# A change to a kernel

A Trainium2 kernel in raw Bass. Each change is traced through the code before it is run; then its result is given, and at the end why.

## The inputs

From the reference program:

~~~python
kernel_name = 'mk_conv_seq_d2_conv_nchw256_r2_99af2b'
~~~

The reference program's inputs, by name, type and shape:

~~~text
x: float32 [16, 128, 32, 32]
L0_conv_conv_w: float32 [128, 128]
L0_conv_bn_gamma: float32 [128]
L0_conv_bn_beta: float32 [128]
L0_conv_convW_w: float32 [128, 256, 3, 3]
L0_conv_convW_b: float32 [128]
L0_conv_bnW_gamma: float32 [128]
L0_conv_bnW_beta: float32 [128]
L1_conv_W: float32 [128, 128]
L1_conv_b: float32 [128]
~~~

## The kernel

This version passes the check below. Parts that the changes do not touch are left out, as marked.

~~~python
import concourse.bass as bass
from concourse import mybir
from contextlib import ExitStack
def wavelet_conv_median_kernel(nc, x, w1_t, w3_t, w2_t, vectors, out):
    fp32 = mybir.dt.float32
    fp32r = mybir.dt.float32r
    ALU = mybir.AluOpType
    ACT = mybir.ActivationFunctionType
    IMAGES, CH, H, W = x.shape
    PIX = H * W
    HALF = PIX // 2
    BANDS = 4
    BAND = PIX // BANDS
    DIAG = BANDS - 1
    BANK = 512
    BH, BW = H // 2, W // 2
    KY = KX = 3
    PITCH = W + 1
    COLS = H * PITCH + 1
    ROWS = H + 1
    EPS = 1e-5
    LOW = -1.0e30
    PAIRS = IMAGES // 2
    R_HALF, X_HALF = 0, 1
    WARM_UP, KEEP_WARM = 8, 30
    FILLS = {n: 1 for n in range(6, 16)}
    PRE = (2, 3)
    SPLIT = tuple(range(4, IMAGES))
    BY_DVE = (0, 2)
    BY_POOL = tuple(n for n in range(IMAGES) if n not in BY_DVE)
    SUMMED = (1, 3, 7, 9, 12)
    OWN = [n for n in range(IMAGES) if n not in SUMMED]
    BN3_AT, FINISH_AT = 11, (15, 17, 19, 21, 23, 25, 27, 29)
    HALVED = (0, 1)
    UNITS = [(n, row, rows) for n in range(IMAGES)
             for row, rows in (((0, H // 2), (H // 2, H // 2)) if n in HALVED else ((0, H),))]
    PARTS_ALL = 2 * len(UNITS)
    def last_unit(n):
        return max(u for u, unit in enumerate(UNITS) if unit[0] == n)
    x_img = x.rearrange("n c h w -> c n (h w)")
    out_img = out.rearrange("n c h w -> c n (h w)")
    ctx = ExitStack()
    with ctx:
        def sb(name, shape, dt=fp32):
            return ctx.enter_context(nc.sbuf_tensor(name, shape, dt))
        def sem(name):
            return ctx.enter_context(nc.semaphore(name))
        def at(ap, off, dims):
            return bass.AP(ap.tensor, ap.offset + off, [list(ap.ap[0])] + [list(d) for d in dims])
        y = sb("y", [CH, (IMAGES * ROWS + 1) * W])
        z = sb("z", [CH, IMAGES, PIX])
        raw_place = sb("raw_place", [CH, PIX])
        xu03 = [sb(f"xu03_{k}", [CH, PIX]) for k in range(2)]
        ru12 = [sb(f"ru12_{k}", [CH, PIX]) for k in range(2)]
        ru03 = [sb(f"ru03_{k}", [CH, PIX]) for k in range(2)]
        x_hi, x_lo = (sb(n, [CH, PIX], fp32r) for n in ("x_hi", "x_lo"))
        taps_hi, taps_lo = (sb(n, [CH, 2 * KY * CH], fp32r) for n in ("taps_hi", "taps_lo"))
        UP = BW + 1
        ODD = H * UP
        eo = sb("eo", [CH, 2 * H * UP + 1])
        wt = sb("wt", [CH, 2 * KY * KX * CH])
        v1 = sb("v1", [CH, 2 * KY * CH])
        w1 = sb("w1", [CH, CH])
        w2 = sb("w2", [CH, CH])
        p_kept = [sb(f"p_kept{k}", [CH, BANK]) for k in range(2)]
        sorted_cols = sb("sorted_cols", [CH, 3 * COLS])
        col_lo, col_mid, col_hi = (sorted_cols[:, k * COLS:(k + 1) * COLS] for k in range(3))
        odd_rows = [sorted_cols[:, k * HALF:(k + 1) * HALF] for k in range(2)]
        outer_taps = sorted_cols[:, PIX:PIX + 2 * KY * CH]
# ... lines 70 to 85 left out
        zeros = sb("zeros", [CH, CH], mybir.dt.bfloat16)
        zero_cols = at(zeros[:, :], 0, [[0, BANK // CH], [1, CH]])
        singles = sb("singles", [CH, 19])
        (abs_g3, neg_abs_g3, signed_b, beta_bias2, y_total, sq_total, mean3, off3, neg_off3, sq_eps3, var3, sd3, r3, newton3,
         scale3, neg_scale3, shift3, shift3_bias2, mid3) = (singles[:, k:k + 1] for k in range(19))
        conv_ps = ctx.enter_context(nc.psum_tensor("conv_ps", [CH, 2, PIX], fp32))
        one_ps = ctx.enter_context(nc.psum_tensor("one_ps", [CH, 2, PIX], fp32))
        tmp1, tmp2 = one_ps[:, 0, :], one_ps[:, 1, :]
        x_in = [sem(f"x_in{n}") for n in range(IMAGES)]
        raw_in = [sem(f"raw_in{k}") for k in range(2)]
        hi_taps_made = sem("hi_taps_made")
        lo_taps_made = sem("lo_taps_made")
        x_hi_made = sem("x_hi_made")
        x_lo_made = sem("x_lo_made")
        vec_in = sem("vec_in")
        w1_in = sem("w1_in")
        w2_in = sem("w2_in")
        w3_in = [sem(f"w3_in{k}") for k in range(2)]
        pads_set = sem("pads_set")
        w1_halved = sem("w1_halved")
        xu12_by_dve = sem("xu12_by_dve")
        xu12_by_pool = sem("xu12_by_pool")
        z_made = sem("z_made")
        odd_kept = sem("odd_kept")
        bands_made = sem("bands_made")
# ... lines 111 to 128 left out
        ru12_made = sem("ru12_made")
# ... lines 130 to 133 left out
        xu03_made = sem("xu03_made")
        x_edges_made = sem("x_edges_made")
        p_done = sem("p_done")
        q_done = sem("q_done")
        p_copied = sem("p_copied")
        seeded = sem("seeded")
        y_done = sem("y_done")
# ... lines 141 to 157 left out
        out_ready = sem("out_ready")
        out_sent = sem("out_sent")
        def slot(n):
            first = n * (ROWS * W) + W
            return y[:, first:first + PIX]
        def zslot(n):
            return z[:, n, :]
        def even_rows(ap):
            return at(ap, 0, [[HALF, 2], [2 * BW, BH], [1, BW]])
        def other_rows(ap):
            return at(ap, BW, [[HALF, 2], [2 * BW, BH], [1, BW]])
        def raw(n):
            return ru03[1] if n == 1 else raw_place
        def fl(t):
            return t.bitcast(fp32)
        def mid_taps(half):
            return at(wt[:, :], (half * KY * KX + 1) * CH, [[KX * CH, KY], [1, CH]])
        def tap_part(t, b):
            return at(t[:, :], b * KY * CH, [[CH, KY], [1, CH]])
        def whole_taps(b):
            return at(v1[:, :], X_HALF * KY * CH, [[CH, KY], [1, CH]]) if b == 0 else mid_taps(X_HALF)
        def wait_xu12(engine, n):
            if n in BY_DVE:
                engine.wait_ge(xu12_by_dve, BY_DVE.index(n) + 1)
            else:
                engine.wait_ge(xu12_by_pool, BY_POOL.index(n) + 1)
        def make_xu12(v, n):
            e, o = at(zslot(n), 0, [[2, HALF]]), at(zslot(n), 1, [[2, HALF]])
            v.tensor_tensor(slot(n)[:, 0:HALF], e, o, ALU.add)
            return v.tensor_tensor(slot(n)[:, HALF:PIX], e, o, ALU.subtract)
        def make_ru12(v, n):
            a_v = at(zslot(n), 0, [[HALF, 2], [BW, BH], [1, BW]])
            h_d = at(zslot(n), BAND, [[HALF, 2], [BW, BH], [1, BW]])
            v.tensor_tensor(even_rows(ru12[n % 2][:, :]), a_v, h_d, ALU.add)
            return v.tensor_tensor(other_rows(ru12[n % 2][:, :]), a_v, h_d, ALU.subtract)
        block = ctx.enter_context(nc.Block())
        @block.sync
        def _(sp):
            sp.dma_start(w1[:, :], w1_t).then_inc(w1_in, 16)
            w3_cols = w3_t.rearrange("c t o -> c (t o)")
            for n in range(IMAGES):
                sp.dma_start(zslot(n), x_img[:, n, :]).then_inc(x_in[n], 16)
                if n == 5:
                    sp.dma_start(vec[:, :], vectors).then_inc(vec_in, 16)
                if n in (5, 9):
                    half = X_HALF if n == 5 else R_HALF
                    cols = slice(half * KY * KX * CH, (half + 1) * KY * KX * CH)
                    sp.dma_start(wt[:, cols], w3_cols[:, cols]).then_inc(w3_in[half], 16)
            sp.dma_start(w2[:, :], w2_t).then_inc(w2_in, 16)
            for n in range(IMAGES):
                if n >= 2:
                    sp.wait_ge(raw_in[n % 2], 16 * (n // 2))
                    sp.wait_ge(xu03_made, n if n > 2 else 1)
                    sp.wait_ge(x_edges_made, n if n > 2 else 1)
                sp.dma_start(raw(n)[:, :], x_img[:, n, :]).then_inc(raw_in[n % 2], 16)
            for n in range(IMAGES - 1):
                if n in SUMMED:
                    sp.wait_ge(out_by_pool, SUMMED.index(n) + 1)
                else:
                    sp.wait_ge(out_ready, OWN.index(n) + 1)
                sp.dma_start(out_img[:, n, :], slot(n)).then_inc(out_sent, 16)
            for part in range(2):
                sp.wait_ge(out_ready, len(OWN) + part)
                half = slice(part * HALF, (part + 1) * HALF)
                sp.dma_start(out_img[:, IMAGES - 1, half], slot(IMAGES - 1)[:, half]).then_inc(out_sent, 16)
            sp.wait_ge(out_sent, 16 * (IMAGES + 1))
        @block.gpsimd
        def _(pool):
            G = nc.gpsimd
            G.memset(at(y[:, :], 0, [[ROWS * W, IMAGES + 1], [1, W]]), LOW)
            G.memset(at(eo[:, :], BW, [[UP, H]]), 0.0)
            G.memset(at(eo[:, :], ODD, [[UP, H]]), 0.0).then_inc(pads_set, 1)
            def mix_taps(half, count):
                pool.wait_ge(w3_in[half], 16)
                row = [[KX * CH, KY], [1, CH]]
                left, mid, right = (at(wt[:, :], (half * KY * KX + kx) * CH, row) for kx in range(KX))
                dense = [[CH, KY], [1, CH]]
                outer = at(outer_taps, half * KY * CH, dense)
                G.tensor_tensor(outer, left, right, ALU.add).then_inc(outer_summed, 1)
                pool.wait_ge(outer_summed, count)
                G.tensor_tensor(at(v1[:, :], half * KY * CH, dense), mid, outer, ALU.add).then_inc(v1_mixed, 1)
                pool.wait_ge(v1_mixed, count)
                return G.tensor_tensor(mid, mid, outer, ALU.subtract)
            for n in BY_POOL:
                pool.wait_ge(x_in[n], 16)
                make_xu12(G, n).then_inc(xu12_by_pool, 1)
                if n == min(FILLS) - 1:
                    mix_taps(X_HALF, 1).then_inc(x_taps_mixed, 1)
            mix_taps(R_HALF, 2).then_inc(taps_mixed, 1)
            def make_xu03(n):
                k = n % 2
                pool.wait_ge(raw_in[k], 16 * (n // 2 + 1))
                if n >= 2:
                    pool.wait_ge(y_done, 2 * (last_unit(n - 2) + 1))
                r = raw(n)[:, :]
                G.tensor_tensor(at(xu03[k][:, :], 1, [[BW, H], [1, BW - 1]]), at(r, 1, [[W, H], [2, BW - 1]]),
                                at(r, 3, [[W, H], [2, BW - 1]]), ALU.subtract)
                G.tensor_tensor(at(xu03[k][:, :], HALF, [[BW, H], [1, BW - 1]]), at(r, 2, [[W, H], [2, BW - 1]]),
                                at(r, 0, [[W, H], [2, BW - 1]]), ALU.subtract).then_inc(xu03_made, 1)
            def make_ru03(n):
                k = n % 2
                pool.wait_ge(ru12_made, n + 1)
                u1, u2 = (at(ru12[k][:, :], off, [[BW, H], [1, BW]]) for off in (0, HALF))
                even = at(eo[:, :], 0, [[UP, H], [1, BW]])
                right = at(eo[:, :], 1, [[UP, H], [1, BW]])
                left = at(eo[:, :], ODD, [[UP, H], [1, BW]])
                odd = at(eo[:, :], ODD + 1, [[UP, H], [1, BW]])
                if n > 0:
                    pool.wait_ge(ru03_made, n)
                G.tensor_tensor(even, u1, u2, ALU.add)
                G.tensor_tensor(odd, u1, u2, ALU.subtract).then_inc(eo_made, 1)
                pool.wait_ge(eo_made, n + 1)
                if n >= 2:
                    pool.wait_ge(rows_read, last_unit(n - 2) + 1)
                G.tensor_tensor(at(ru03[k][:, :], 0, [[BW, H], [1, BW]]), left, odd, ALU.subtract)
                G.tensor_tensor(at(ru03[k][:, :], HALF, [[BW, H], [1, BW]]), right, even, ALU.subtract).then_inc(ru03_made, 1)
            def make_lo(n):
                pool.wait_ge(x_hi_made, SPLIT.index(n) + 1)
                G.tensor_tensor(x_lo[:, :], slot(n), fl(x_hi[:, :]), ALU.subtract).then_inc(x_lo_made, 1)
            pool.wait_ge(pads_set, 1)
            for n in range(2):
                make_xu03(n)
            pool.wait_ge(x_edges_made, 2)
            for n in range(2):
                make_ru03(n)
            for b in range(2):
                pool.wait_ge(hi_taps_made, b + 1)
                G.tensor_tensor(tap_part(taps_lo, b), whole_taps(b), tap_part(fl(taps_hi), b), ALU.subtract).then_inc(lo_taps_made, 1)
            for n in range(2, IMAGES):
                if n > 3:
                    pool.wait_ge(mids_read, last_unit(n - 3) + 1)
                pool.wait_ge(bands_normed, n + 1)
                pool.wait_ge(q_done, last_unit(n - 2) + 1)
                pool.wait_ge(ru03_made, n - 1)
                make_ru12(G, n).then_inc(ru12_made, 1)
                if n in SPLIT:
                    make_lo(n)
                make_ru03(n)
                make_xu03(n)
            def map_x1(n):
                G.tensor_scalar(slot(n), slot(n), scale3[:, :], shift3_bias2[:, :], ALU.mult, ALU.add).then_inc(x1_by_pool, 1)
            pool.wait_ge(bn3_ready, 1)
            def corners_of_halves(n, count):
                for b in range(2):
                    pool.wait_ge(half_normed, count + b)
                    G.memset(at(zslot(n), b * (H - 1) * W, [[W - 1, 2]]), 0.0).then_inc(half_ready, 1)
            corners_of_halves(0, 1)
            map_x1(0)
            for n in range(1, IMAGES - 1):
                pool.wait_ge(med_normed, n)
                G.memset(at(zslot(n), 0, [[(H - 1) * W, 2], [W - 1, 2]]), 0.0).then_inc(med_ready, 1)
                if n in OWN:
                    map_x1(n)
                if n - 3 in SUMMED:
                    pool.wait_ge(x1_by_act, SUMMED.index(n - 3) + 1)
                    pool.wait_ge(mix_kept, SUMMED.index(n - 3) + 1)
                    G.tensor_tensor(slot(n - 3), slot(n - 3), zslot(n - 3), ALU.add).then_inc(out_by_pool, 1)
            map_x1(IMAGES - 1)
            if IMAGES - 4 in SUMMED:
                pool.wait_ge(x1_by_act, len(SUMMED))
                pool.wait_ge(mix_kept, len(SUMMED))
                G.tensor_tensor(slot(IMAGES - 4), slot(IMAGES - 4), zslot(IMAGES - 4), ALU.add).then_inc(out_by_pool, 1)
            corners_of_halves(IMAGES - 1, 3)
        @block.tensor
        def _(pe):
            def bank(u, b):
                return conv_ps[:, u % 2, b * BANK:(b + 1) * BANK]
            def through_w1(n):
                wait_xu12(pe, n)
                if n >= 2:
                    pe.wait_ge(bands_made, n - 1)
                for b in range(2):
                    mm = nc.tensor.matmul(one_ps[:, n % 2, b * BANK:(b + 1) * BANK], w1[:, :],
                                          slot(n)[:, b * BANK:(b + 1) * BANK], start=True, stop=True)
                mm.then_inc(z_made, 1)
            def taps(half, kx, ky):
                if kx is None:
                    return v1[:, (half * KY + ky) * CH:(half * KY + ky + 1) * CH]
                col = (half * KY * KX + ky * KX + kx) * CH
                return wt[:, col:col + CH]
            KY_ORDER = (1, 0, 2)
            def product(u, b, half, kx, plane, ky, start=False, stop=False, onto=False):
                n, row, rows = UNITS[u]
                dy = ky - 1
                r0, r1 = max(row, -dy), min(row + rows, H - dy)
                return nc.tensor.matmul(bank(u, b)[:, (r0 - row) * BW:(r1 - row) * BW], taps(half, kx, ky),
                                        plane[:, (r0 + dy) * BW:(r1 + dy) * BW], start=start, stop=stop, skip_group_check=onto)
            def planes(pair_of_planes):
                return pair_of_planes[:, 0:HALF], pair_of_planes[:, HALF:PIX]
            def pq_of_x(u, b, ky):
                plane = planes(slot(UNITS[u][0]))[b]
                product(u, b, X_HALF, (None, 1)[b], plane, ky, start=ky == KY_ORDER[0])
            def split_products(u, b, part, parts_taps, start=False, stop=False):
                for ky in KY_ORDER:
                    dy = ky - 1
                    r0, r1 = max(0, -dy), min(H, H - dy)
                    col = (b * KY + ky) * CH
                    mm = nc.tensor.matmul(bank(u, b)[:, r0 * BW:r1 * BW], parts_taps[:, col:col + CH],
                                          part[:, b * HALF + (r0 + dy) * BW:b * HALF + (r1 + dy) * BW],
                                          start=start and ky == KY_ORDER[0], stop=stop and ky == KY_ORDER[-1])
                return mm
            def split_pq(u, b, done):
                n = UNITS[u][0]
                pe.wait_ge(x_hi_made, SPLIT.index(n) + 1)
                split_products(u, b, x_hi, taps_hi, start=True)
                if n == SPLIT[0]:
                    pe.wait_ge(lo_taps_made, b + 1)
                split_products(u, b, x_hi, taps_lo)
                if b == 0:
                    pe.wait_ge(ru12_made, n + 1)
                for ky in KY_ORDER:
                    product(u, b, R_HALF, (None, 1)[b], planes(ru12[n % 2][:, :])[b], ky)
                pe.wait_ge(x_lo_made, SPLIT.index(n) + 1)
                split_products(u, b, x_lo, taps_hi, stop=True).then_inc(done, 1)
            def pq_of_r(u, b, done):
                plane = planes(ru12[UNITS[u][0] % 2][:, :])[b]
                onto = UNITS[u][0] in PRE
                for ky in KY_ORDER:
                    mm = product(u, b, R_HALF, (None, 1)[b], plane, ky, stop=ky == KY_ORDER[-1] and not onto, onto=onto)
                mm.then_inc(done, 1)
            def fill_bank(u, b):
                rest = slice(UNITS[u][2] * BW, BANK)
                nc.tensor.matmul(bank(u, b)[:, rest], zeros[:, :], at(zeros[:, :], 0, [[0, (BANK - UNITS[u][2] * BW) // CH], [1, CH]]),
                                 start=False, stop=False, skip_group_check=True)
            def pq(u):
                for b, done in enumerate((p_done, q_done)):
                    pe.wait_ge(squares_summed, 2 * (u - 2) + b + 1)
                    if UNITS[u][0] in SPLIT:
                        split_pq(u, b, done)
                        continue
                    if UNITS[u][0] in PRE:
                        pe.wait_ge(pre_put, 2 * PRE.index(UNITS[u][0]) + b + 1)
                    else:
                        for ky in KY_ORDER:
                            pq_of_x(u, b, ky)
                    if u + 2 < len(UNITS) and UNITS[u + 2][0] in PRE and UNITS[u][2] < H:
                        fill_bank(u, b)
                    if b == 0:
                        pe.wait_ge(ru12_made, UNITS[u][0] + 1)
                    pq_of_r(u, b, done)
            def outputs(u):
                n = UNITS[u][0]
                pe.wait_ge(seeded, u + 1)
                pe.wait_ge(xu03_made, n + 1)
                pe.wait_ge(x_edges_made, n + 1)
                for b in range(2):
                    for ky in KY_ORDER:
                        product(u, b, X_HALF, (0, 2)[b], planes(xu03[n % 2][:, :])[b], ky, onto=True)
                    if b == 0:
                        pe.wait_ge(ru03_made, n + 1)
                    for ky in KY_ORDER:
                        mm = product(u, b, R_HALF, (0, 2)[b], planes(ru03[n % 2][:, :])[b], ky, onto=True)
                    mm.then_inc(y_done, 1)
            pe.wait_ge(warm, 1)
            for _ in range(WARM_UP):
                nc.tensor.matmul(conv_ps[:, 0, 0:BANK], zeros[:, :], zero_cols, start=True, stop=True)
            pe.wait_ge(w1_halved, 1)
            early = [(u, b, ky) for u in range(2) for b in range(2) for ky in KY_ORDER]
            for n in range(IMAGES):
                through_w1(n)
                if n == min(FILLS):
                    pe.wait_ge(taps_halved, 2)
                for _ in range(FILLS.get(n, 0)):
                    pq_of_x(*early.pop(0))
            for u, b, ky in early:
                pq_of_x(u, b, ky)
            for i, n in enumerate(PRE):
                pe.wait_ge(bands_made, IMAGES - 1 + i)
                for b in range(2):
                    for ky in KY_ORDER:
                        dy = ky - 1
                        r0, r1 = max(0, -dy), min(H, H - dy)
                        mm = nc.tensor.matmul(one_ps[:, i, b * BANK + r0 * BW:b * BANK + r1 * BW], taps(X_HALF, (None, 1)[b], ky),
                                              planes(slot(n))[b][:, (r0 + dy) * BW:(r1 + dy) * BW],
                                              start=ky == KY_ORDER[0], stop=ky == KY_ORDER[-1])
                mm.then_inc(pre_done, 1)
            pe.wait_ge(taps_mixed, 1)
            pe.wait_ge(first_sums_made, 1)
            pq_of_r(0, 0, p_done)
            pe.wait_ge(ru12_made, 1)
            pq_of_r(0, 1, q_done)
            for b, done in enumerate((p_done, q_done)):
# ... lines 440 to 445 left out
            def mix(n, k):
                if 0 < n < IMAGES - 1:
                    pe.wait_ge(med_ready, n)
                for b in range(2):
                    if n in (0, IMAGES - 1):
                        pe.wait_ge(half_ready, (1 if n == 0 else 3) + b)
                    half = slice(b * BANK, (b + 1) * BANK)
                    mm = nc.tensor.matmul(conv_ps[:, k, half], w2[:, :], zslot(n)[:, half], start=True, stop=True)
                    if b == 1 or n == IMAGES - 1:
                        mm.then_inc(mix_done, 1)
            other = len(UNITS) % 2
            pe.wait_ge(squares_summed, PARTS_ALL - 2)
# ... lines 458 to 470 left out
        def _(act):
            S = nc.scalar
            act.wait_ge(w1_in, 16)
            S.mul(w1[:, :], w1[:, :], 0.5).then_inc(w1_halved, 1)
            def keep_odd(n):
                act.wait_ge(z_made, n + 1)
                if n >= 2:
                    act.wait_ge(bands_made, n - 1)
                S.activation(at(odd_rows[n % 2], 0, [[BAND, 2], [BW, BH], [1, BW]]), other_rows(one_ps[:, n % 2, :]),
                             ACT.Identity).then_inc(odd_kept, 1)
            def diag_sums(src, shape, group, first=False):
                total, squares = (t[:, group:group + 1] for t in (diag_sum, diag_sq))
                if not first:
                    act.wait_ge(diag_summed, 2 * group)
                S.activation(at(unread, 0, shape), src, ACT.Identity, accum_out=total).then_inc(diag_summed, 1)
                if first:
                    act.wait_ge(diag_summed, 1)
                    S.mul(diag_neg_shift[:, :], total, -1.0 / (2 * BAND)).then_inc(diag_shift_set, 1)
                    act.wait_ge(diag_shift_set, 1)
                S.activation(at(unread, HALF, shape), src, ACT.Square, bias=diag_neg_shift[:, :], accum_out=squares).then_inc(diag_summed, 1)
            def pair_diag_sums(p):
                act.wait_ge(bands_made, 2 * p + 2)
                two = z[:, 2 * p:2 * p + 2, :].rearrange("c a q -> c (a q)")
                diag_sums(at(two, DIAG * BAND, [[PIX, 2], [1, BAND]]), [[BAND, 2], [1, BAND]], p, p == 0)
            for n in range(IMAGES):
                keep_odd(n)
                if n == min(FILLS) - 1:
                    act.wait_ge(x_taps_mixed, 1)
                    mid = at(wt[:, :], (X_HALF * KY * KX + 1) * CH, [[KX * CH, KY], [1, CH]])
                    S.mul(v1[:, X_HALF * KY * CH:2 * KY * CH], v1[:, X_HALF * KY * CH:2 * KY * CH], 0.5).then_inc(taps_halved, 1)
                    S.mul(mid, mid, 0.5).then_inc(taps_halved, 1)
                if n >= 3 and n % 2:
                    pair_diag_sums((n - 3) // 2)
            for i in range(2):
                n = IMAGES - 2 + i
                act.wait_ge(bands_made, n + 1)
                diag_sums(z[:, n, DIAG * BAND:PIX], [[1, BAND]], PAIRS - 1 + i)
            def norm_bands(n):
                for b in range(BANDS):
                    band = zslot(n)[:, b * BAND:(b + 1) * BAND]
                    ins = S.activation(band, band, ACT.Relu, bias=bn1[:, 5, b:b + 1], scale=bn1[:, 4, b:b + 1])
                    if n == 0 and b == 1:
                        ins.then_inc(first_pair_normed, 1)
                ins.then_inc(bands_normed, 1)
            def x_edges(n):
                k = n % 2
                act.wait_ge(raw_in[k], 16 * (n // 2 + 1))
                if n >= 2:
                    act.wait_ge(y_done, 2 * (last_unit(n - 2) + 1))
                S.mul(at(xu03[k][:, :], 0, [[HALF + BW - 1, 2], [BW, H]]), at(raw(n)[:, :], 1, [[W - 3, 2], [W, H]]),
                      -1.0).then_inc(x_edges_made, 1)
            def round_x(n):
                if n != SPLIT[0]:
                    act.wait_ge(q_done, last_unit(SPLIT[SPLIT.index(n) - 1]) + 1)
                S.activation(x_hi[:, :], slot(n), ACT.Identity).then_inc(x_hi_made, 1)
            act.wait_ge(var1_ready, 1)
            S.sqrt(bn1[:, 1, :], bn1[:, 0, :]).then_inc(sd1_ready, 1)
            for n in range(2):
                x_edges(n)
            act.wait_ge(taps_halved, 2)
            for b in range(2):
                S.activation(tap_part(taps_hi, b), whole_taps(b), ACT.Identity).then_inc(hi_taps_made, 1)
            act.wait_ge(bn1_ready, 1)
            for n in range(2):
                norm_bands(n)
            def keep_p(u):
                cols = UNITS[u][2] * BW
                act.wait_ge(p_done, u + 1)
                if u >= 2:
                    act.wait_ge(seeded, u - 1)
                S.activation(p_kept[u % 2][:, 0:cols], conv_ps[:, u % 2, 0:cols], ACT.Identity).then_inc(p_copied, 1)
            def keep_y(u, b):
                n, row, rows = UNITS[u]
                part, cols = 2 * u + b, rows * BW
                src = conv_ps[:, u % 2, b * BANK:b * BANK + cols]
                act.wait_ge(y_done, part + 1)
                S.activation(at(slot(n), row * W + b, [[2, cols]]), src, ACT.Identity, scale=sgn[:, :],
                             accum_out=y_sum[:, part:part + 1]).then_inc(y_kept, 1)
                if part == 0:
                    act.wait_ge(y_kept, 1)
                    S.mul(neg_shift[:, :], y_sum[:, 0:1], -1.0 / cols).then_inc(shift_set, 1)
                    act.wait_ge(shift_set, 1)
                S.activation(src, src, ACT.Square, bias=neg_shift[:, :], scale=sgn[:, :],
                             accum_out=y_sq[:, part:part + 1]).then_inc(squares_summed, 1)
            act.wait_ge(sgn_ready, 1)
            for u in range(2):
                keep_p(u)
            for i, n in enumerate(PRE):
                act.wait_ge(pre_done, i + 1)
                S.activation(slot(n), one_ps[:, i, :], ACT.Identity).then_inc(pre_kept, 1)
            norm_bands(2)
            def put_early(u, b):
                n = UNITS[u][0]
                act.wait_ge(pre_kept, PRE.index(n) + 1)
                act.wait_ge(squares_summed, 2 * (u - 2) + b + 1)
                S.activation(conv_ps[:, u % 2, b * BANK:(b + 1) * BANK], slot(n)[:, b * BANK:(b + 1) * BANK],
                             ACT.Identity).then_inc(pre_put, 1)
            for u in range(len(UNITS)):
                n, row, rows = UNITS[u]
                for b in range(2):
                    keep_y(u, b)
                    if u + 2 < len(UNITS) and UNITS[u + 2][0] in PRE:
                        put_early(u + 2, b)
                if u + 2 < len(UNITS):
                    keep_p(u + 2)
                if u == last_unit(n):
                    if n + 2 < IMAGES:
                        x_edges(n + 2)
                    if n + 3 < IMAGES:
                        norm_bands(n + 3)
                if u + 2 < len(UNITS) and UNITS[u + 2][0] + 1 in SPLIT and u + 2 == last_unit(UNITS[u + 2][0]) and u > 1:
                    round_x(UNITS[u + 2][0] + 1)
            act.wait_ge(var3_ready, 1)
            S.sqrt(sd3[:, :], var3[:, :]).then_inc(sd3_ready, 1)
            act.wait_ge(bn3_ready, 1)
            def norm_median(n):
                act.wait_ge(med_made, n + 1)
                if n in (0, IMAGES - 1):
                    for b in range(2):
                        half = z[:, n, b * BANK:(b + 1) * BANK]
                        S.activation(half, half, ACT.Relu, bias=shift3[:, :], scale=scale3[:, :]).then_inc(half_normed, 1)
                    return
                S.activation(zslot(n), zslot(n), ACT.Relu, bias=shift3[:, :], scale=scale3[:, :]).then_inc(med_normed, 1)
            for n in range(IMAGES):
                norm_median(n)
                if n in SUMMED:
                    S.activation(slot(n), slot(n), ACT.Relu, bias=shift3[:, :], scale=scale3[:, :]).then_inc(x1_by_act, 1)
                if n - 2 in SUMMED:
                    act.wait_ge(mix_done, n - 1)
                    S.activation(zslot(n - 2), conv_ps[:, n % 2, :], ACT.Identity, bias=cb2).then_inc(mix_kept, 1)
        @block.vector
        def _(dve):
            count = [0]
            def after(back=0):
                dve.wait_ge(dve_done, count[0] - back)
            def step(ins):
                count[0] += 1
                ins.then_inc(dve_done, 1)
            def chain(*args, op):
                step(op(*args))
                after()
            V = nc.vector
            V.memset(zeros[:, :], 0.0).then_inc(warm, 1)
            def split_x(n):
                dve.wait_ge(x_in[n], 16)
                make_xu12(V, n).then_inc(xu12_by_dve, 1)
            def bands(n):
                dve.wait_ge(odd_kept, n + 1)
                even = even_rows(one_ps[:, n % 2, :])
                odd = at(odd_rows[n % 2], 0, [[BAND, 2], [BW, BH], [1, BW]])
                V.tensor_tensor(at(zslot(n), 0, [[HALF, 2], [BW, BH], [1, BW]]), even, odd, ALU.add)
                V.tensor_tensor(at(zslot(n), BAND, [[HALF, 2], [BW, BH], [1, BW]]), even, odd, ALU.subtract).then_inc(bands_made, 1)
            def pair_stats(p, b):
                dve.wait_ge(bands_made, 2 * p + 2)
                two = z[:, 2 * p:2 * p + 2, :].rearrange("c a q -> c (a q)")
                step(V.bn_stats(stats1[:, b, p, :], at(two, b * BAND, [[PIX, 2], [1, BAND]])))
            def image_stats(n, group):
                dve.wait_ge(bands_made, n + 1)
                for b in range(DIAG):
                    step(V.bn_stats(stats1[:, b, group, :], z[:, n, b * BAND:(b + 1) * BAND]))
# ... lines 631 to 648 left out
            def aggregate(b):
                step(V.bn_aggr(mv1[:, b, :], stats1[:, b, :, :].rearrange("c a s -> c (a s)")))
# ... lines 651 to 691 left out
            def seed_even(u):
                cols = UNITS[u][2] * BW
                p_bank, q_bank = (conv_ps[:, u % 2, b * BANK:b * BANK + cols] for b in range(2))
                dve.wait_ge(p_copied, u + 1)
                dve.wait_ge(q_done, u + 1)
                V.tensor_tensor(p_bank, p_kept[u % 2][:, 0:cols], q_bank, ALU.add)
            def seed_odd(u):
                cols = UNITS[u][2] * BW
                q_bank = conv_ps[:, u % 2, BANK:BANK + cols]
                V.tensor_tensor(q_bank, p_kept[u % 2][:, 0:cols], q_bank, ALU.subtract).then_inc(seeded, 1)
            def median(n, kept, pair0=0, pairs=BH, step=step, early=None, late=None):
                r0, nr = 2 * pair0, 2 * pairs
                first = n * (ROWS * W) + r0 * W
                top = y[:, first:first + (nr + 2) * W]
                dve.wait_ge(y_kept, kept)
                even = at(top, W, [[2 * W, pairs], [1, W]])
                odd = at(top, 2 * W, [[2 * W, pairs], [1, W]])
                third = at(top, 0, [[2 * W, pairs], [3 * W, 2], [1, W]])
                def sorted_rows(off):
                    return at(tmp1, off, [[W, pairs], [1, W]])
                def twice(off):
                    return at(tmp1, off, [[W, pairs], [0, 2], [1, W]])
                def cols(t):
                    return at(t, r0 * PITCH + 1, [[2 * PITCH, pairs], [PITCH, 2], [1, W]])
                def highs():
                    return at(zslot(n), r0 * W, [[W, nr], [1, W]])
                step(V.tensor_tensor(sorted_rows(0), even, odd, ALU.min))
                V.tensor_tensor(sorted_rows(HALF), even, odd, ALU.max).then_inc(rows_read, 1)
                after()
                step(V.tensor_tensor(cols(col_mid), twice(0), third, ALU.max))
                if n > 0:
                    dve.wait_ge(med_made, n)
                step(V.tensor_tensor(cols(col_lo), twice(0), third, ALU.min))
                dve.wait_ge(rows_read, kept // 2)
                step(V.tensor_tensor(cols(col_hi), twice(HALF), third, ALU.max))
                after(2)
                step(V.tensor_tensor(cols(col_mid), twice(HALF), cols(col_mid), ALU.min))
                def pair(t, k):
                    return at(t, r0 * PITCH + 1 + k, [[PITCH, nr], [2, BW]])
                def outer(t):
                    return at(t, r0 * PITCH, [[PITCH, nr], [2, BW], [3, 2]])
                def both(off):
                    return at(tmp1, off, [[BW, nr], [1, BW], [0, 2]])
                def padded(t):
                    return at(t, r0 * PITCH + 1, [[PITCH, nr], [2, BW], [1, 2]])
                def body(t):
                    return at(t, r0 * PITCH + 1, [[PITCH, nr], [1, W]])
                p1 = at(tmp1, 0, [[BW, nr], [1, BW]])
                p2 = at(tmp1, HALF, [[BW, nr], [1, BW]])
                dense3 = at(tmp2, 0, [[W, nr], [2, BW], [1, 2]])
                dense = at(tmp2, 0, [[W, nr], [1, W]])
                after(2)
                step(V.tensor_tensor(p1, pair(col_lo, 0), pair(col_lo, 1), ALU.max))
                after(1)
                step(V.tensor_tensor(p2, pair(col_hi, 0), pair(col_hi, 1), ALU.min))
                after(1)
                step(V.tensor_tensor(dense3, both(0), outer(col_lo), ALU.max))
                after(1)
                step(V.tensor_tensor(at(zslot(n), r0 * W, [[W, nr], [2, BW], [1, 2]]), both(HALF), outer(col_hi), ALU.min))
                after(1)
                step(V.tensor_tensor(p1, pair(col_mid, 0), pair(col_mid, 1), ALU.min))
                after(1)
                V.tensor_tensor(p2, pair(col_mid, 0), pair(col_mid, 1), ALU.max).then_inc(mids_read, 1)
                if early is not None:
                    seed_even(early)
                    seed_odd(early)
                after(1)
                step(V.tensor_tensor(body(col_lo), dense, highs(), ALU.min))
                dve.wait_ge(mids_read, kept // 2)
                step(V.tensor_tensor(padded(col_hi), both(HALF), outer(col_mid), ALU.min))
                after(1)
# ... lines 763 to 780 left out
            EARLY, LATE = {}, {}
# ... lines 782 to 784 left out
            def medians(pieces, step=step):
                for n, pair0, pairs, u in pieces:
                    ins = median(n, 2 * (u + 1), pair0, pairs, step, EARLY.get(u), LATE.get(u))
                    if pair0 + pairs == BH:
                        ins.then_inc(med_made, 1)
                    else:
                        step(ins)
# ... lines 792 to 802 left out
            def second_batch_norm():
                dve.wait_ge(squares_summed, PARTS_ALL)
                N = IMAGES * PIX
# ... lines 806 to 827 left out
            def finish(n, first=0, count=PIX, part=0):
                dve.wait_ge(x1_by_pool, OWN.index(n) + 1)
                dve.wait_ge(mix_done, n + 1 + part)
                v = slot(n)[:, first:first + count]
                V.scalar_tensor_tensor(v, v, cb2, conv_ps[:, n % 2, first:first + count], ALU.max, ALU.add).then_inc(out_ready, 1)
# ... lines 833 to 836 left out
            def step_and_more(ins):
                step(ins)
                done[0] += 1
                if done[0] in place:
                    place.pop(done[0])()
# ... lines 842 to 848 left out
def kernel(**inputs):
# ... lines 850 to 866 left out
    aps = [nc.dram_tensor(k, v.shape, mybir.dt.from_np(v.dtype), kind="ExternalInput").ap() for k, v in arrays.items()]
    shape = arrays["x"].shape
    out = nc.dram_tensor("out", shape, mybir.dt.float32, kind="ExternalOutput").ap()
# ... lines 870 to 873 left out
~~~

## The check

Each version is built for the chip and then run in the instruction-level simulator with its race detector on. The run must end, and the outputs must be finite and agree with the reference within bounds. A version can fail by a data race, a semaphore race, a deadlock, NaN or inf, wrong values, a read of memory that it has not written, or a refusal by the build. The simulator fills memory that was never written with NaN and refuses most reads of bytes that still belong to an earlier tile.

## Change 1, to the kernel above

~~~diff
--- before.py
+++ after.py
@@ -26,6 +26,7 @@
     FILLS = {n: 1 for n in range(6, 16)}
     PRE = (2, 3)
     SPLIT = tuple(range(4, IMAGES))
+    SPLIT0 = tuple(range(4, IMAGES))
     BY_DVE = (0, 2)
     BY_POOL = tuple(n for n in range(IMAGES) if n not in BY_DVE)
     SUMMED = (1, 3, 7, 9, 12)
@@ -49,11 +50,12 @@
             return bass.AP(ap.tensor, ap.offset + off, [list(ap.ap[0])] + [list(d) for d in dims])
         y = sb("y", [CH, (IMAGES * ROWS + 1) * W])
         z = sb("z", [CH, IMAGES, PIX])
-        raw_place = sb("raw_place", [CH, PIX])
         xu03 = [sb(f"xu03_{k}", [CH, PIX]) for k in range(2)]
         ru12 = [sb(f"ru12_{k}", [CH, PIX]) for k in range(2)]
         ru03 = [sb(f"ru03_{k}", [CH, PIX]) for k in range(2)]
         x_hi, x_lo = (sb(n, [CH, PIX], fp32r) for n in ("x_hi", "x_lo"))
+        u0_hi, u0_lo = x_hi[:, 0:HALF], x_lo[:, 0:HALF]
+        w0_hi, w0_lo = (sb(n, [CH, KY * CH], fp32r) for n in ("w0_hi", "w0_lo"))
         taps_hi, taps_lo = (sb(n, [CH, 2 * KY * CH], fp32r) for n in ("taps_hi", "taps_lo"))
         UP = BW + 1
         ODD = H * UP
@@ -95,6 +97,11 @@
         raw_in = [sem(f"raw_in{k}") for k in range(2)]
         hi_taps_made = sem("hi_taps_made")
         lo_taps_made = sem("lo_taps_made")
+        w0_hi_made = sem("w0_hi_made")
+        w0_lo_made = sem("w0_lo_made")
+        u0_hi_made = sem("u0_hi_made")
+        u0_lo_made = sem("u0_lo_made")
+        highs_read = sem("highs_read")
         x_hi_made = sem("x_hi_made")
         x_lo_made = sem("x_lo_made")
         vec_in = sem("vec_in")
@@ -167,7 +174,11 @@
         def other_rows(ap):
             return at(ap, BW, [[HALF, 2], [2 * BW, BH], [1, BW]])
         def raw(n):
-            return ru03[1] if n == 1 else raw_place
+            return ru03[n][:, :] if n < 2 else zslot(n)
+        def outer_left_taps():
+            return at(wt[:, :], X_HALF * KY * KX * CH, [[KX * CH, KY], [1, CH]])
+        def w0_part(t):
+            return at(t[:, :], 0, [[CH, KY], [1, CH]])
         def fl(t):
             return t.bitcast(fp32)
         def mid_taps(half):
@@ -207,9 +218,8 @@
             for n in range(IMAGES):
                 if n >= 2:
                     sp.wait_ge(raw_in[n % 2], 16 * (n // 2))
-                    sp.wait_ge(xu03_made, n if n > 2 else 1)
-                    sp.wait_ge(x_edges_made, n if n > 2 else 1)
-                sp.dma_start(raw(n)[:, :], x_img[:, n, :]).then_inc(raw_in[n % 2], 16)
+                    sp.wait_ge(ru12_made, n + 1)
+                sp.dma_start(raw(n), x_img[:, n, :]).then_inc(raw_in[n % 2], 16)
             for n in range(IMAGES - 1):
                 if n in SUMMED:
                     sp.wait_ge(out_by_pool, SUMMED.index(n) + 1)
@@ -249,23 +259,25 @@
                 pool.wait_ge(raw_in[k], 16 * (n // 2 + 1))
                 if n >= 2:
                     pool.wait_ge(y_done, 2 * (last_unit(n - 2) + 1))
-                r = raw(n)[:, :]
+                r = raw(n)
                 G.tensor_tensor(at(xu03[k][:, :], 1, [[BW, H], [1, BW - 1]]), at(r, 1, [[W, H], [2, BW - 1]]),
                                 at(r, 3, [[W, H], [2, BW - 1]]), ALU.subtract)
                 G.tensor_tensor(at(xu03[k][:, :], HALF, [[BW, H], [1, BW - 1]]), at(r, 2, [[W, H], [2, BW - 1]]),
                                 at(r, 0, [[W, H], [2, BW - 1]]), ALU.subtract).then_inc(xu03_made, 1)
-            def make_ru03(n):
+            even = at(eo[:, :], 0, [[UP, H], [1, BW]])
+            right = at(eo[:, :], 1, [[UP, H], [1, BW]])
+            left = at(eo[:, :], ODD, [[UP, H], [1, BW]])
+            odd = at(eo[:, :], ODD + 1, [[UP, H], [1, BW]])
+            def make_eo(n):
                 k = n % 2
                 pool.wait_ge(ru12_made, n + 1)
                 u1, u2 = (at(ru12[k][:, :], off, [[BW, H], [1, BW]]) for off in (0, HALF))
-                even = at(eo[:, :], 0, [[UP, H], [1, BW]])
-                right = at(eo[:, :], 1, [[UP, H], [1, BW]])
-                left = at(eo[:, :], ODD, [[UP, H], [1, BW]])
-                odd = at(eo[:, :], ODD + 1, [[UP, H], [1, BW]])
                 if n > 0:
                     pool.wait_ge(ru03_made, n)
                 G.tensor_tensor(even, u1, u2, ALU.add)
                 G.tensor_tensor(odd, u1, u2, ALU.subtract).then_inc(eo_made, 1)
+            def make_ru03(n):
+                k = n % 2
                 pool.wait_ge(eo_made, n + 1)
                 if n >= 2:
                     pool.wait_ge(rows_read, last_unit(n - 2) + 1)
@@ -274,15 +286,22 @@
             def make_lo(n):
                 pool.wait_ge(x_hi_made, SPLIT.index(n) + 1)
                 G.tensor_tensor(x_lo[:, :], slot(n), fl(x_hi[:, :]), ALU.subtract).then_inc(x_lo_made, 1)
+            def make_u0_lo(n):
+                pool.wait_ge(highs_read, last_unit(n - 1) + 1)
+                pool.wait_ge(u0_hi_made, SPLIT0.index(n) + 1)
+                G.tensor_tensor(u0_lo, xu03[n % 2][:, 0:HALF], fl(u0_hi), ALU.subtract).then_inc(u0_lo_made, 1)
             pool.wait_ge(pads_set, 1)
             for n in range(2):
                 make_xu03(n)
             pool.wait_ge(x_edges_made, 2)
             for n in range(2):
+                make_eo(n)
                 make_ru03(n)
             for b in range(2):
                 pool.wait_ge(hi_taps_made, b + 1)
                 G.tensor_tensor(tap_part(taps_lo, b), whole_taps(b), tap_part(fl(taps_hi), b), ALU.subtract).then_inc(lo_taps_made, 1)
+            pool.wait_ge(w0_hi_made, 1)
+            G.tensor_tensor(w0_part(w0_lo), outer_left_taps(), w0_part(fl(w0_hi)), ALU.subtract).then_inc(w0_lo_made, 1)
             for n in range(2, IMAGES):
                 if n > 3:
                     pool.wait_ge(mids_read, last_unit(n - 3) + 1)
@@ -290,10 +309,14 @@
                 pool.wait_ge(q_done, last_unit(n - 2) + 1)
                 pool.wait_ge(ru03_made, n - 1)
                 make_ru12(G, n).then_inc(ru12_made, 1)
+                make_eo(n)
                 if n in SPLIT:
                     make_lo(n)
                 make_ru03(n)
                 make_xu03(n)
+                if n - 1 in SPLIT0:
+                    make_u0_lo(n - 1)
+            make_u0_lo(IMAGES - 1)
             def map_x1(n):
                 G.tensor_scalar(slot(n), slot(n), scale3[:, :], shift3_bias2[:, :], ALU.mult, ALU.add).then_inc(x1_by_pool, 1)
             pool.wait_ge(bn3_ready, 1)
@@ -395,18 +418,37 @@
                     if b == 0:
                         pe.wait_ge(ru12_made, UNITS[u][0] + 1)
                     pq_of_r(u, b, done)
+            def u0_products(u, part, parts_taps):
+                n, row, rows = UNITS[u]
+                for ky in KY_ORDER:
+                    dy = ky - 1
+                    r0, r1 = max(row, -dy), min(row + rows, H - dy)
+                    mm = nc.tensor.matmul(bank(u, 0)[:, (r0 - row) * BW:(r1 - row) * BW], parts_taps[:, ky * CH:(ky + 1) * CH],
+                                          part[:, (r0 + dy) * BW:(r1 + dy) * BW], start=False, stop=False, skip_group_check=True)
+                return mm
             def outputs(u):
                 n = UNITS[u][0]
                 pe.wait_ge(seeded, u + 1)
                 pe.wait_ge(xu03_made, n + 1)
                 pe.wait_ge(x_edges_made, n + 1)
                 for b in range(2):
-                    for ky in KY_ORDER:
-                        product(u, b, X_HALF, (0, 2)[b], planes(xu03[n % 2][:, :])[b], ky, onto=True)
+                    rounded = b == 0 and n in SPLIT0
+                    if rounded:
+                        if n == SPLIT0[0]:
+                            pe.wait_ge(w0_lo_made, 1)
+                        pe.wait_ge(u0_hi_made, SPLIT0.index(n) + 1)
+                        u0_products(u, u0_hi, w0_hi)
+                        u0_products(u, u0_hi, w0_lo)
+                    else:
+                        for ky in KY_ORDER:
+                            product(u, b, X_HALF, (0, 2)[b], planes(xu03[n % 2][:, :])[b], ky, onto=True)
                     if b == 0:
                         pe.wait_ge(ru03_made, n + 1)
                     for ky in KY_ORDER:
                         mm = product(u, b, R_HALF, (0, 2)[b], planes(ru03[n % 2][:, :])[b], ky, onto=True)
+                    if rounded:
+                        pe.wait_ge(u0_lo_made, SPLIT0.index(n) + 1)
+                        mm = u0_products(u, u0_lo, w0_hi)
                     mm.then_inc(y_done, 1)
             pe.wait_ge(warm, 1)
             for _ in range(WARM_UP):
@@ -517,11 +559,13 @@
                 act.wait_ge(raw_in[k], 16 * (n // 2 + 1))
                 if n >= 2:
                     act.wait_ge(y_done, 2 * (last_unit(n - 2) + 1))
-                S.mul(at(xu03[k][:, :], 0, [[HALF + BW - 1, 2], [BW, H]]), at(raw(n)[:, :], 1, [[W - 3, 2], [W, H]]),
+                S.mul(at(xu03[k][:, :], 0, [[HALF + BW - 1, 2], [BW, H]]), at(raw(n), 1, [[W - 3, 2], [W, H]]),
                       -1.0).then_inc(x_edges_made, 1)
             def round_x(n):
                 if n != SPLIT[0]:
-                    act.wait_ge(q_done, last_unit(SPLIT[SPLIT.index(n) - 1]) + 1)
+                    act.wait_ge(q_done, last_unit(n - 1) + 1)
+                    if n - 2 in SPLIT0:
+                        act.wait_ge(y_done, 2 * last_unit(n - 2) + 1)
                 S.activation(x_hi[:, :], slot(n), ACT.Identity).then_inc(x_hi_made, 1)
             act.wait_ge(var1_ready, 1)
             S.sqrt(bn1[:, 1, :], bn1[:, 0, :]).then_inc(sd1_ready, 1)
@@ -530,6 +574,7 @@
             act.wait_ge(taps_halved, 2)
             for b in range(2):
                 S.activation(tap_part(taps_hi, b), whole_taps(b), ACT.Identity).then_inc(hi_taps_made, 1)
+            S.activation(w0_part(w0_hi), outer_left_taps(), ACT.Identity).then_inc(w0_hi_made, 1)
             act.wait_ge(bn1_ready, 1)
             for n in range(2):
                 norm_bands(n)
@@ -569,17 +614,27 @@
                 n, row, rows = UNITS[u]
                 for b in range(2):
                     keep_y(u, b)
+                    if b == 0 and n + 2 in SPLIT and n in SPLIT0:
+                        round_x(n + 2)
                     if u + 2 < len(UNITS) and UNITS[u + 2][0] in PRE:
                         put_early(u + 2, b)
                 if u + 2 < len(UNITS):
                     keep_p(u + 2)
                 if u == last_unit(n):
+                    if n + 1 in SPLIT0:
+                        if n + 2 < IMAGES:
+                            act.wait_ge(p_done, last_unit(n + 2) + 1)
+                        else:
+                            act.wait_ge(p_done, len(UNITS))
+                        act.wait_ge(xu03_made, n + 2)
+                        act.wait_ge(x_edges_made, n + 2)
+                        S.activation(u0_hi, xu03[(n + 1) % 2][:, 0:HALF], ACT.Identity).then_inc(u0_hi_made, 1)
                     if n + 2 < IMAGES:
                         x_edges(n + 2)
                     if n + 3 < IMAGES:
                         norm_bands(n + 3)
-                if u + 2 < len(UNITS) and UNITS[u + 2][0] + 1 in SPLIT and u + 2 == last_unit(UNITS[u + 2][0]) and u > 1:
-                    round_x(UNITS[u + 2][0] + 1)
+                    if n + 3 in SPLIT and n + 1 not in SPLIT0:
+                        round_x(n + 3)
             act.wait_ge(var3_ready, 1)
             S.sqrt(sd3[:, :], var3[:, :]).then_inc(sd3_ready, 1)
             act.wait_ge(bn3_ready, 1)
@@ -743,10 +798,10 @@
                 after(2)
                 step(V.tensor_tensor(p1, pair(col_lo, 0), pair(col_lo, 1), ALU.max))
                 after(1)
-                step(V.tensor_tensor(p2, pair(col_hi, 0), pair(col_hi, 1), ALU.min))
-                after(1)
+                V.tensor_tensor(p2, pair(col_hi, 0), pair(col_hi, 1), ALU.min).then_inc(highs_read, 1)
+                after()
                 step(V.tensor_tensor(dense3, both(0), outer(col_lo), ALU.max))
-                after(1)
+                dve.wait_ge(highs_read, kept // 2)
                 step(V.tensor_tensor(at(zslot(n), r0 * W, [[W, nr], [2, BW], [1, 2]]), both(HALF), outer(col_hi), ALU.min))
                 after(1)
                 step(V.tensor_tensor(p1, pair(col_mid, 0), pair(col_mid, 1), ALU.min))
~~~

### Trace

1. The hunks in order, with what each touches.
   - `SPLIT0` is images 4 up.
   - `raw_place` is removed. `u0_hi`, `u0_lo` alias the first half of `x_hi`, `x_lo`. `w0_hi`, `w0_lo` are new.
   - There are five new semaphores. `raw(n)` becomes `ru03[n]` or `zslot(n)`, with helpers for the left taps.
   - The SP raw reload now waits on `ru12_made`.
   - Pool: `make_ru03` is split into `make_eo` and `make_ru03`. `make_u0_lo` and the `w0_lo` write are added.
   - PE: `u0_products` goes into bank 0 of each unit, and `outputs` has new waits.
   - ACT: the waits and places of `round_x` change, and `w0_hi` and `u0_hi` are written.
   - DVE: the `p2` step on `col_hi` now increments `highs_read` instead of `dve_done`.

2. Numbers. `FILLS` reaches 15 and `SUMMED` reaches 12, so 16 images are taken as an inference. Units 0 to 3 are images 0 and 1, then `last_unit(n)` is n+2, giving 18 units. With 1024 pixels, `raw_place` frees 4096 bytes per partition and the two w0 tensors take 3072, so space shrinks.

3. Does the reload into `zslot(n)` destroy live bands? `make_ru12(G, n)` is their last reader, and its last instruction gives `ru12_made` n+1. It ran after `bands_normed` n+1. SP waits `ru12_made, n + 1`, and also for the full count of the previous same-parity load. For n=2 the values are 3 and 16; for n=15 they are 16 and 112. Here a partial DMA count cannot satisfy a full-count wait, since SP issues no load before the previous same-parity load is complete.

4. Can median(n) overwrite raw pixels still being read? It starts at `y_kept`, after `y_done`. `outputs` first waits `xu03_made, n + 1` and `x_edges_made, n + 1`, so both readers have finished. For images 0 and 1 the raw pixels lie in `ru03[n]`. Pool waits `x_edges_made, 2` after its own two reads, before `make_ru03(0)` writes.

5. The eo hoist. `make_eo(n)` keeps `ru12_made, n + 1` and `ru03_made, n`, and `make_ru03` keeps `eo_made, n + 1`. The `make_lo` between them touches neither `eo` nor `ru12`.

6. Who writes the w0 bytes? ACT rounds `wt` at `X_HALF * KY * KX * CH` with step KX*CH, the same columns as `taps(X_HALF, 0, ky)`. ACT had waited on `x_taps_mixed`, which follows Pool's `w3_in` wait. Nothing printed changes the left taps. Pool waits `w0_hi_made` and PE waits `w0_lo_made, 1` at image 4, which covers both tensors.

7. Does `u0_hi` for image 4 trample image 5's rounded x? ACT writes it at u=5, n=3, after `p_done` 8, which is unit 7, image 5. That product group read the first halves of `x_hi` and `x_lo`, and it followed `x_lo_made`, hence Pool's read. The q group reads only offset `b * HALF`, the second half, so the halves are disjoint. ACT also waits `xu03_made` 5 and `x_edges_made` 5.

8. `u0_lo` for image 4: Pool waits `u0_hi_made` 1, so p of image 5 is finished with the first half of `x_lo`. Pool's earlier `xu03` write is covered through ACT's wait. The next writers of that `xu03` wait for `y_done` 14, which follows all `u0_products`.

9. `round_x` placement. n=1 gives 4 and n=2 gives 5. From n=4 the call after `keep_y(u, 0)` gives 6, and it ends with n=13 giving 15. Each image appears once, in order. `round_x(6)` waits `q_done` 8 and `y_done` 13, so image 5's second half and image 4's u0 products are finished. `make_lo(6)` follows `x_hi_made` 3, which inherits both.

10. PE order. The main loop lies in left-out lines 440 to 445. The `squares_summed, 2 * (u - 2) + b + 1` wait requires `pq(u)` after `outputs(u-2)`, and ACT does `keep_p(u+2)` before `keep_y(u+1)`. Both suit outputs(u), pq(u+2), although the printed lines do not prove it.
    - In that order, ACT at u=5 needs p of unit 7, which needs `x_lo_made` 2 from Pool's iteration 5. That precedes `make_u0_lo(4)`.
    - `outputs(6)` then gets `u0_hi_made` 1 and `u0_lo_made` 1.
    - At the end, `u0_hi(15)` waits `p_done` 18, and the trailing `make_u0_lo(15)` waits `highs_read` 17. No cycle appears if median 14 reaches that point before needing image 15's sums.

11. Operand legality. PE pairs fp32r with fp32r, in the same shape as `split_products`. Pool touches only SBUF, as the PSUM page of the Trainium skill demands. `start=False` adds where has-written bits are set. The pq group's first matmul set them over the full columns, and by the skill's PSUM page the DVE seed does not alter them. Row ranges for ky=0 and 2 match `product`.

12. Median counts. After step `p1`, `p2` is unstepped. `after()` waits for `p1`, which `dense3` reads. `dve.wait_ge(highs_read, kept // 2)` covers `p2` before `both(HALF)` is read. The next `after(1)` waits for `dense3` before `p1` is overwritten, and the one after waits for the highs write before `p2` is overwritten. `highs_read` rises once per median call, as `rows_read` does, and unit u waits u+1. A DVE read-after-write needs a wait even on one engine, and each has one.

13. Does the lost step move anything else? `step_and_more` counts steps, and `place` appears keyed by `BN3_AT` 11 and `FINISH_AT` up to 29.
    - Median of nine takes 18 operations here, three of them unstepped before, so 15 steps; now 14.
    - If two medians use `step_and_more`, 30 steps become 28, and key 29 is not reached inside them.
    - What happens to keys left over is in left-out lines 842 to 848. The `place.pop` form fits a later flush of the rest, but equally an assertion. This stays open.
    - Moving BN3 one operation later in median 14 keeps it after `highs_read`, so step 10's condition holds. Extra steps inserted only tighten `after(back)`.

14. Weighing. No printed line shows a race, a wrong value or a cycle. The riskiest new access is `u0_hi` over the first half of `x_hi`, closed by `act.wait_ge(p_done, last_unit(n + 2) + 1)`. The remaining doubt is the finish at step 29; if it were dropped, SP would wait on `out_ready` for ever. The forecast is a pass, with a hang as the main alternative.

Verdict before the run: it passes the check (chance of passing: 66 in 100).

### Result

The version passed the check. It also gave the right result on a Trainium2 chip.

## Why change 1 passed

A near version failed with a data race:

~~~text
RaceCondition: Single-core race (core 0)
READ(xu03_1) without proper synchronization with prior op WRITE(xu03_1) which is Activation instruction #234, but this READ is only synchronized with Activation instructions through #233.
Prior Instruction I-2080 : ACT Activation wait:S[y_done]>=32 out=[dt.float32@xu03_1_set:[[1024, 128], [527, 2], [16, 32]]] in=[dt.float32@z_set+15361:[[16384, 128], [29, 2], [32, 32]], 0, -1, 0] func=ActivationFunctionType.Identity  update:S[x_edges_made]++1
[cut]
~~~

From that version to this one:

~~~diff
--- before.py
+++ after.py
@@ -628,4 +628,5 @@
                             act.wait_ge(p_done, len(UNITS))
                         act.wait_ge(xu03_made, n + 2)
+                        act.wait_ge(x_edges_made, n + 2)
                         S.activation(u0_hi, xu03[(n + 1) % 2][:, 0:HALF], ACT.Identity).then_inc(u0_hi_made, 1)
                     if n + 2 < IMAGES:
~~~

The easiest place to break is ACT's rounding of `xu03[(n + 1) % 2][:, 0:HALF]`. It reads the edge column that `x_edges(n + 1)` wrote earlier on the same engine. If the unprinted reader is this activation, the message shows that the checker does not take queue order as synchronizing the pair. The skill's Vector page likewise reports stale same-engine reads, with a ScalarE accumulator case.

The near version differs only by lacking `act.wait_ge(x_edges_made, n + 2)`. Its message names the write, I-2080. `y_done>=32` means `2 * (last_unit(13) + 1)`, and `z_set+15361` is pixel 1 of image 15, so the write is `x_edges(15)` into `xu03_1`. The reader is not printed. It is likely the `u0_hi` activation at n=14, where this version waits for `x_edges_made` 16.

Earlier images have likely indirect cover. ACT waits `p_done` for image n+2, whose products waited on `x_hi_made`, and that `round_x(n + 2)` was issued after `x_edges(n + 1)`. At n=14 there is no image 16. `p_done` 18 reflects `round_x(15)`, issued at n=13 before `x_edges(15)`. Nor does `xu03_made` 16 cover `x_edges(15)`.

The overwrite by `u0_hi` of the rounded x in `x_hi` is guarded by the `p_done` wait. In the other direction, `round_x` waits for `q_done` and, where u0 was rounded, `y_done`.

The trace in hindsight. The forecast was right. Step 7 decided it, quoting both the `p_done` wait and "x_edges_made 5". It did not say that the latter closes a same-engine read after write, and it traced only image 4, not image 15, where that wait alone orders the pair. Step 14 named the `p_done` wait instead.

False, step 1: "`u0_products` goes into bank 0 of each unit". It runs only for `n in SPLIT0`, which is units 6 to 17.

Step 13's "18 operations here", "15 steps; now 14" and the 30 and 28 rest on left-out lines. The printed part of `median` has 14 operations, 12 stepped before and 11 now.

The 16 images of step 2 are confirmed by the message's stride 16384, over 1024 pixels. The pass settles in the simulator the doubts about PE order and about the finish at step 29.

To carry over. When a change makes an engine read a buffer partly written earlier by that same engine, check for a wait on that write's own semaphore. Check the last iteration especially, where indirect cover through another engine can run out.
